# Drain of the software pipeline: the last tile's hidden quantisation done in halves one step earlier, with its transposes in other PSUM banks, and the attention gating moved up

A Trainium2 kernel in raw Bass, reviewed for correctness before it was run.

## The reference

~~~python
import numpy as np
import jax
import jax.numpy as jnp
def _softmax(x, axis=-1):
    return jax.nn.softmax(x, axis=axis)
def _gelu(x):
    return jax.nn.gelu(x, approximate=True)
def _silu(x):
    return jax.nn.silu(x)
def _sigmoid(x):
    return jax.nn.sigmoid(x)
def _layernorm(x, axis=-1, eps=1e-05):
    m = jnp.mean(x, axis=axis, keepdims=True)
    v = jnp.var(x, axis=axis, keepdims=True)
    return (x - m) / jnp.sqrt(v + eps)
def _scatter_add(tgt, idx, src, axis=0):
    return tgt.at[idx].add(src)
def _segment_sum(src, seg, n):
    return jax.ops.segment_sum(src, seg, n)
kernel_name = 'mk_seq_postln_d1_jaxref_r4_f0de2a'
def setup_inputs(seed: int=0):
    np.random.seed(seed)
    _w = jnp.asarray
    def _L0_attn_setup():
        import jax, jax.numpy as jnp
        import numpy as np
        B, T, C = (4, 512, 256)
        H = 16
        D = C // H
        EPS = 1e-05
        def _rwkv_scan(r, k, v, w):
            b, t, c = r.shape
            wh = w.reshape(H, D)
            def split(u):
                return u.reshape(b, t, H, D).transpose(1, 0, 2, 3)
            rT, kT, vT = (split(r), split(k), split(v))
            def step(state, inp):
                kt, vt, rt = inp
                state = state * wh[None, :, :, None] + kt[..., :, None] * vt[..., None, :]
                out = jnp.einsum('bhij,bhj->bhi', state, rt)
                return (state, out)
            state0 = jnp.zeros((b, H, D, D), r.dtype)
            _, outs = jax.lax.scan(step, state0, (kT, vT, rT))
            return outs.transpose(1, 0, 2, 3).reshape(b, t, c)
        key = jax.random.key(seed)
        ks = jax.random.split(key, 14)
        std = 1.0 / np.sqrt(C)
        inp = {'x': jax.random.normal(ks[0], (B, T, C), jnp.float32), 'time_decay': jax.random.uniform(ks[1], (C,), jnp.float32, -0.1, -0.01), 'time_mix_k': jax.random.uniform(ks[2], (C,), jnp.float32, -0.1, 0.1), 'time_mix_v': jax.random.uniform(ks[3], (C,), jnp.float32, -0.1, 0.1), 'time_mix_r': jax.random.uniform(ks[4], (C,), jnp.float32, -0.1, 0.1), 'time_mix_g': jax.random.uniform(ks[5], (C,), jnp.float32, -0.1, 0.1), 'W_r': jax.random.normal(ks[6], (C, C), jnp.float32) * std, 'W_k': jax.random.normal(ks[7], (C, C), jnp.float32) * std, 'W_v': jax.random.normal(ks[8], (C, C), jnp.float32) * std, 'W_g': jax.random.normal(ks[9], (C, C), jnp.float32) * std, 'W_o': jax.random.normal(ks[10], (C, C), jnp.float32) * std, 'ln_gamma': jnp.ones((C,), jnp.float32), 'ln_beta': jnp.zeros((C,), jnp.float32)}
        return inp
    _L0_attn_in = _L0_attn_setup()
    def _L0_ffn_setup():
        import jax, jax.numpy as jnp
        import numpy as np
        BLOCK = 16
        _GRID = jnp.array([0.0, 0.5, 1.0, 1.5, 2.0, 3.0, 4.0, 6.0], dtype=jnp.float32)
        _MID = jnp.array([0.25, 0.75, 1.25, 1.75, 2.5, 3.5, 5.0], dtype=jnp.float32)
        def fp4_quant_dequant(x):
            shape = x.shape
            xb = x.reshape(shape[:-1] + (shape[-1] // BLOCK, BLOCK))
            scale = jnp.max(jnp.abs(xb), axis=-1, keepdims=True) / 6.0
            scale = jnp.maximum(scale, jnp.float32(1e-12))
            xn = xb / scale
            idx = jnp.searchsorted(_MID, jnp.abs(xn))
            q = _GRID[idx] * jnp.sign(xn) * scale
            return q.reshape(shape)
        def fp4_linear(x, w):
            xq = fp4_quant_dequant(x)
            wq = fp4_quant_dequant(w)
            return jnp.einsum('bsk,nk->bsn', xq, wq)
        key = jax.random.key(seed)
        k1, k2, k3, k4 = jax.random.split(key, 4)
        H, I = (256, 704)
        x = jax.random.normal(k1, (4, 1024, H), dtype=jnp.float32)
        w_gate = jax.random.normal(k2, (I, H), dtype=jnp.float32) * 0.02
        w_up = jax.random.normal(k3, (I, H), dtype=jnp.float32) * 0.02
        w_down = jax.random.normal(k4, (H, I), dtype=jnp.float32) * 0.02
        return {'x': x, 'w_gate': w_gate, 'w_up': w_up, 'w_down': w_down}
    _L0_ffn_in = _L0_ffn_setup()
    _d = {'L0_attn_x': _L0_attn_in['x'], 'L0_attn_time_decay': _L0_attn_in['time_decay'], 'L0_attn_time_mix_k': _L0_attn_in['time_mix_k'], 'L0_attn_time_mix_v': _L0_attn_in['time_mix_v'], 'L0_attn_time_mix_r': _L0_attn_in['time_mix_r'], 'L0_attn_time_mix_g': _L0_attn_in['time_mix_g'], 'L0_attn_W_r': _L0_attn_in['W_r'], 'L0_attn_W_k': _L0_attn_in['W_k'], 'L0_attn_W_v': _L0_attn_in['W_v'], 'L0_attn_W_g': _L0_attn_in['W_g'], 'L0_attn_W_o': _L0_attn_in['W_o'], 'L0_attn_ln_gamma': _L0_attn_in['ln_gamma'], 'L0_attn_ln_beta': _L0_attn_in['ln_beta'], 'L0_ffn_w_gate': _L0_ffn_in['w_gate'], 'L0_ffn_w_up': _L0_ffn_in['w_up'], 'L0_ffn_w_down': _L0_ffn_in['w_down']}
    _x0 = _d['L0_attn_x']
    _d['L0_attn_x'] = jax.random.normal(jax.random.fold_in(jax.random.key(seed), 1), (4, 1024, 256), dtype=_x0.dtype)
    del _x0
    return _d
def reference(L0_attn_x, L0_attn_time_decay, L0_attn_time_mix_k, L0_attn_time_mix_v, L0_attn_time_mix_r, L0_attn_time_mix_g, L0_attn_W_r, L0_attn_W_k, L0_attn_W_v, L0_attn_W_g, L0_attn_W_o, L0_attn_ln_gamma, L0_attn_ln_beta, L0_ffn_w_gate, L0_ffn_w_up, L0_ffn_w_down):
    def _L0_attn_ref(x, time_decay, time_mix_k, time_mix_v, time_mix_r, time_mix_g, W_r, W_k, W_v, W_g, W_o, ln_gamma, ln_beta):
        import jax, jax.numpy as jnp
        import numpy as np
        B, T, C = (4, 512, 256)
        H = 16
        D = C // H
        EPS = 1e-05
        def _rwkv_scan(r, k, v, w):
            b, t, c = r.shape
            wh = w.reshape(H, D)
            def split(u):
                return u.reshape(b, t, H, D).transpose(1, 0, 2, 3)
            rT, kT, vT = (split(r), split(k), split(v))
            def step(state, inp):
                kt, vt, rt = inp
                state = state * wh[None, :, :, None] + kt[..., :, None] * vt[..., None, :]
                out = jnp.einsum('bhij,bhj->bhi', state, rt)
                return (state, out)
            state0 = jnp.zeros((b, H, D, D), r.dtype)
            _, outs = jax.lax.scan(step, state0, (kT, vT, rT))
            return outs.transpose(1, 0, 2, 3).reshape(b, t, c)
        xx = jnp.concatenate([x[:, 1:2, :], x[:, :-1, :]], axis=1) - x
        xk = x + xx * time_mix_k
        xv = x + xx * time_mix_v
        xr = x + xx * time_mix_r
        xg = x + xx * time_mix_g
        r = xr @ W_r.T
        k = xk @ W_k.T
        v = xv @ W_v.T
        g = jax.nn.sigmoid(xg @ W_g.T)
        w = jnp.exp(-jnp.exp(time_decay))
        attn = _rwkv_scan(r, k, v, w)
        y = attn * g @ W_o.T
        mu = jnp.mean(y, axis=-1, keepdims=True)
        var = jnp.mean(jnp.square(y - mu), axis=-1, keepdims=True)
        return (y - mu) / jnp.sqrt(var + EPS) * ln_gamma + ln_beta
    def _L0_ffn_ref(x, w_gate, w_up, w_down):
        import jax, jax.numpy as jnp
        import numpy as np
        BLOCK = 16
        _GRID = jnp.array([0.0, 0.5, 1.0, 1.5, 2.0, 3.0, 4.0, 6.0], dtype=jnp.float32)
        _MID = jnp.array([0.25, 0.75, 1.25, 1.75, 2.5, 3.5, 5.0], dtype=jnp.float32)
        def fp4_quant_dequant(x):
            shape = x.shape
            xb = x.reshape(shape[:-1] + (shape[-1] // BLOCK, BLOCK))
            scale = jnp.max(jnp.abs(xb), axis=-1, keepdims=True) / 6.0
            scale = jnp.maximum(scale, jnp.float32(1e-12))
            xn = xb / scale
            idx = jnp.searchsorted(_MID, jnp.abs(xn))
            q = _GRID[idx] * jnp.sign(xn) * scale
            return q.reshape(shape)
        def fp4_linear(x, w):
            xq = fp4_quant_dequant(x)
            wq = fp4_quant_dequant(w)
            return jnp.einsum('bsk,nk->bsn', xq, wq)
        gate = fp4_linear(x, w_gate)
        y = fp4_linear(x, w_up)
        h = jax.nn.silu(gate) * y
        return fp4_linear(h, w_down)
    x = L0_attn_x
    x = _layernorm(x + _L0_attn_ref(x, L0_attn_time_decay, L0_attn_time_mix_k, L0_attn_time_mix_v, L0_attn_time_mix_r, L0_attn_time_mix_g, L0_attn_W_r, L0_attn_W_k, L0_attn_W_v, L0_attn_W_g, L0_attn_W_o, L0_attn_ln_gamma, L0_attn_ln_beta), axis=-1)
    x = _layernorm(x + _L0_ffn_ref(x, L0_ffn_w_gate, L0_ffn_w_up, L0_ffn_w_down), axis=-1)
    return x
_drawn_inputs = setup_inputs
def setup_inputs(seed=0):
    import zlib
    import numpy as np
    out = dict(_drawn_inputs(seed))
    spreads = {'L0_attn_ln_gamma': (1.0, 0.2), 'L0_attn_ln_beta': (0.0, 0.1)}
    factors = {'L0_attn_time_decay': 5.845}
    for name, (base, spread) in spreads.items():
        noise = np.random.default_rng([zlib.crc32(name.encode()), seed]).standard_normal(out[name].shape)
        drawn = base * np.exp(spread * noise) if base else spread * noise
        out[name] = jnp.asarray(drawn.astype(out[name].dtype))
    for name, factor in factors.items():
        out[name] = (out[name] * factor).astype(out[name].dtype)
    return out
~~~

## The kernel before

This version passed the check below.

Parts that the change does not touch are left out, as marked.

~~~python
from contextlib import ExitStack
import concourse.bass as bass
from concourse import mybir
F32 = mybir.dt.float32
F32R = mybir.dt.float32r
I32 = mybir.dt.int32
ALU = mybir.AluOpType
ACT = mybir.ActivationFunctionType
AX = mybir.AxisListType
P = 128
B, T, C = 4, 1024, 256
HEADS, D = 16, 16
HID = 704
BLK = 16
KC = C // P
TPB = T // P
MID = P // 2 - 1
NH = (HID + P - 1) // P
HPAD = NH * P
HH = HID // 2
QUADS = HEADS // 4
EPS = 1e-5
TWO_UP = 0x40800000
ROUND_UP = 0x0B400000
ROUND = 1.5 * 2.0 ** 22
BELOW = 1.0 - 2.0 ** -23
R, V, G, K = range(4)
XR = 8
SAFE_DECAY = 1.0
SCAN = 6
FFN = 1
LAG_MAX = 7 + FFN
# ... lines 33 to 52 left out
        return Tile(b, (c - lag) % TPB, (c - lag) // TPB)
    return tile
def run_tiles(eng, step, looped, ahead=0, early=None):
    def whole(tile, c=None):
        step(tile)
        if early and c is not None:
            early(c)
    for c in range(TPB):
        whole(tile_at(0, c), c)
    last = B - 1 if ahead else B
    if looped:
        with eng.Fori(1, last) as b:
            for c in range(TPB):
                whole(tile_at(b, c))
    else:
        for g in range(TPB, last * TPB):
            whole(tile_at(g // TPB, g % TPB))
    for c in range((B - last) * TPB + LAG_MAX):
        whole(tile_at(last, c))
def turn_at(stage, general):
    return 0 if general else (2, 3, 4)[stage]
def draining(tile, general):
    return not general and tile(0) is None and tile(1) is None
def either_path(eng, flag, run):
    too_fast = eng.value_load(flag[0:1, 0:1], min_val=0, max_val=1)
    with eng.If(too_fast == 0):
        run(False)
    with eng.If(too_fast == 1):
        run(True)
def build(nc, x, time_decay, mix_k, mix_v, mix_r, mix_g, w_r, w_k, w_v, w_g, w_o, gamma, beta,
          w_gate, w_up, w_down, out):
    with ExitStack() as ctx:
        def sb(name, shape, dt=F32):
            return ctx.enter_context(nc.sbuf_tensor(name, shape, dt))[:]
        def sem(name):
            return ctx.enter_context(nc.semaphore(name))
        bank = [ctx.enter_context(nc.psum_tensor(f"bank{i}", [P, 512], F32))[:] for i in range(8)]
        B_T, B_PA, B_PB, B_S0, B_S1, B_O, B_GATE, B_UP = bank
        w_bank = (B_GATE, B_UP)
        s_bank = (B_PA, B_PB, B_S0, B_S1)
        ident = sb("ident", [P, P])
        block = sb("block", [P, P])
        parity = sb("parity", [P, 2])
# ... lines 96 to 179 left out
        gate_loaded, up_loaded, down_loaded = (
            sem("gate_loaded"), sem("up_loaded"), sem("down_loaded"))
        const_step = sem("const_step")
        edecay_done, decay_done = sem("edecay_done"), sem("decay_done")
        tab_step, ipow_tr, block_mm = sem("tab_step"), sem("ipow_tr"), sem("block_mm")
        w_tr, w_moved = sem("w_tr"), sem("w_moved")
        q_step = [sem(f"q_step{i}") for i in range(2)]
        q_ready = sem("q_ready")
        tabs_moved = sem("tabs_moved")
        zeroed = sem("zeroed")
        exceeds_ready, exceeds_sum, flag_ready = (sem("exceeds_ready"), sem("exceeds_sum"),
                                                  sem("flag_ready"))
        select_step, pow_reset, spread, scan_step, scan_reset, carry_reset = (
            sem("select_step"), sem("pow_reset"), sem("spread"), sem("scan_step"),
            sem("scan_reset"), sem("carry_reset"))
        x_tr, r_v_done, g_k_done, v_tr, s_done = (sem("x_tr"), sem("r_v_done"), sem("g_k_done"),
                                                 sem("v_tr"), sem("s_done"))
        o_done, u_done, wo_done, xq_tr, gu_done = (sem("o_done"), sem("u_done"), sem("wo_done"),
                                                  sem("xq_tr"), sem("gu_done"))
        h_tr, down_done = sem("h_tr"), sem("down_done")
        g_done, gate_done = sem("g_done"), sem("gate_done")
        x_moved, x_t_ready, rv_ready, v_tok_ready = (
            sem("x_moved"), sem("x_t_ready"), sem("rv_ready"), sem("v_tok_ready"))
        r_par_ready = sem("r_par_ready")
        tanh_ready, x1_ready, x_norm_ready = sem("tanh_ready"), sem("x1_ready"), sem("x_norm_ready")
        x_rstd, y_rstd = sem("x_rstd"), sem("y_rstd")
        x_mean, y_mean = sem("x_mean"), sem("y_mean")
        s_moved, sig_ready, xq_t_ready, h_t_ready = (sem("s_moved"), sem("sig_ready"),
                                                    sem("xq_t_ready"), sem("h_t_ready"))
        s_masked, gate_pow_ready, rstd_ready, rstd2_ready = (
            sem("s_masked"), sem("gate_pow_ready"), sem("rstd_ready"), sem("rstd2_ready"))
        xb_ready, state_ready, xq_ready, hq_ready = (sem("xb_ready"), sem("state_ready"),
                                                    sem("xq_ready"), sem("hq_ready"))
        shifted, mixed, kd_ready, attn_ready, s_added, s_half_ready = (
            sem("shifted"), sem("mixed"), sem("kd_ready"), sem("attn_ready"), sem("s_added"),
            sem("s_half_ready"))
        ln_step, xquant_step, hid_step, hquant_step, ln2_step = (
            sem("ln_step"), sem("xquant_step"), sem("hid_step"), sem("hquant_step"), sem("ln2_step"))
        y_ready, xq_copied = sem("y_ready"), sem("xq_copied")
        gu_hi_ready, gu_lo_ready = sem("gu_hi_ready"), sem("gu_lo_ready")
        x_in = [sem(f"x_in{i}") for i in range(XR)]
        y_stored = [sem(f"y_stored{i}") for i in range(2)]
        x_rows = x.rearrange("b (c p) f -> (b c) p f", p=P)
# ... lines 223 to 226 left out
        def kd_pair(slot, pair):
            a = kd[:, slot, 64 * pair:64 * pair + 64]
            return bass.AP(tensor=a.tensor, offset=a.offset,
                           ap=[list(a.ap[0]), [3 * D, 2], [1, D]])
        def blocks(ap, n):
            return ap.rearrange("p (a k) -> p a k", a=n)
        def per_block(ap, n):
            return ap[:, 0:n].unsqueeze(2).broadcast_to([ap.shape[0], n, BLK])
        TAIL = HID - (NH - 1) * P
# ... lines 236 to 249 left out
        def _(sp):
# ... lines 251 to 261 left out
            for i, w in enumerate([w_gate, w_up]):
                sp.dma_start(gu_in[last_rows[i], 0, NH - 1], w[full:HID, :]).then_inc(gate_loaded, 16)
            for i, w in enumerate([w_r, w_v, w_g, w_k, w_o]):
                sp.dma_start(w_in[:, i], w.rearrange("(m p) c -> p m c", p=P)).then_inc(w_loaded, 16)
# ... lines 266 to 281 left out
            for i in range(2):
                sp.wait_ge(y_stored[i], 16 * B * TPB // 2 + 1)
        @blk.gpsimd
        def _(pool):
# ... lines 286 to 288 left out
            g.memset(minus, -1.0).then_inc(const_step, 1)
            pool.wait_ge(const_step, 3)
            g.affine_select(out=ident, in_=ones, compare_op=ALU.is_equal, fill=0.0, base=0,
                            pattern=[[-1, P]], channel_multiplier=1).then_inc(const_step, 1)
            g.affine_select(out=block, in_=ones, compare_op=ALU.is_ge, fill=0.0, base=0,
                            pattern=[[-D, P // D], [0, D]], channel_multiplier=1
                            ).then_inc(const_step, 1)
            pool.wait_ge(const_step, 5)
            g.affine_select(out=block, in_=block, compare_op=ALU.is_ge, fill=0.0, base=D - 1,
                            pattern=[[D, P // D], [0, D]], channel_multiplier=-1
# ... lines 299 to 303 left out
            def rstd_of(t, i, general):
                wait(pool, ln_step if i < 2 else ln2_step, t.count(LN if i < 2 else LN2,
                                                                  (3, 8, 4)[i]))
                if i:
                    wait(pool, x1_ready if i == 1 else y_ready, t.count(1, 0))
                g.tensor_tensor(rstd[:, i:i + 1], veps[:, i:i + 1], neg_half, ALU.pow
                                ).then_inc((rstd_ready, x_rstd, y_rstd)[i], 1)
                if i:
                    ready = x_norm_ready if i == 1 else rstd2_ready
                    wait(pool, (rstd_ready, x_rstd, y_rstd)[i], t.count(1, 1))
                    if general:
                        g.tensor_tensor(nmr[:, i:i + 1], mv[:, i, 0:1], rstd[:, i:i + 1], ALU.mult
                                        ).then_inc((rstd_ready, x_mean, y_mean)[i], 1)
                        wait(pool, (rstd_ready, x_mean, y_mean)[i], t.count(1, 1))
                        g.tensor_tensor(nmr[:, i:i + 1], nmr[:, i:i + 1], minus, ALU.mult
                                        ).then_inc(ready, 1)
                    else:
                        g.tensor_scalar(nmr[:, i:i + 1], mv[:, i, 0:1], rstd[:, i:i + 1], -1.0,
                                        ALU.mult, ALU.mult).then_inc(ready, 1)
            def mask(t, q):
                wait(pool, s_moved, t.count(QUADS, q + 1))
                a = scores[:, t.c % 2, 4 * q:4 * q + 4, :]
                g.affine_select(out=a, in_=a, compare_op=ALU.is_ge, fill=0.0, base=0,
                                pattern=[[0, 4], [1, P]], channel_multiplier=-1
                                ).then_inc(s_masked, 1)
            def scale_x(t, general):
                if t is not None:
                    wait(pool, xquant_step, t.count(QN, QN))
                    wait(pool, xq_tr, t.count(1, 1 - (2 if general else TPB)))
                    nb = C // BLK
                    g.tensor_tensor(blocks(xq[:, t.c], nb), blocks(x_grid, nb),
                                    per_block(x_scale, nb), ALU.mult).then_inc(xq_ready, 1)
            def step(tile, general):
                ffn = 0 if general else FFN
                t = None if general else tile(3)
                if t is not None:
                    wait(pool, mixed, t.count(4, 12))
                    mask(t, 0)
                    mask(t, 1)
# ... lines 343 to 345 left out
                if t is not None:
                    wait(pool, x_t_ready, t.count(1, 1))
                    wait(pool, mixed, t.count(4, -4))
                    g.tensor_tensor(shift[:, t.c % 2], x_t[:, t.c % 2, :, 0:P],
                                    x_t[:, t.c % 2, :, 1:P + 1], ALU.subtract).then_inc(shifted, 1)
                    if not general and t.b == 0 and 1 <= t.c <= 4:
                        for n in range(2 * t.c - 2, min(2 * t.c, len(pieces))):
                            dequantize(n)
                        if t.c == 4:
                            pad_hidden()
                t = tile(4)
                if t is not None:
                    if t.first():
                        pool.wait_ge(norm_loaded, 16 * 2)
                    wait(pool, x_in[t.c], t.affine(16, 16))
                    wait(pool, ln_step, t.count(LN, 5 - 2 * LN))
                    g.tensor_tensor(xb[:, t.c % 2], x_tok[:, t.c], beta_b, ALU.add
                                    ).then_inc(xb_ready, 1)
                t = tile(4)
                if t is not None:
                    rstd_of(t, 0, general)
                drain = draining(tile, general)
                t = tile(7 + ffn)
                if t is not None and not drain:
                    rstd_of(t, 2, general)
                t = tile(6 + ffn)
                if t is not None:
                    wait(pool, hquant_step, t.count(QN, QN))
                    wait(pool, h_tr, t.count(1, -1))
                    nb = HID // BLK
                    g.tensor_tensor(blocks(hq[:, t.c % 2, 0:HID], nb), blocks(h_grid, nb),
                                    per_block(h_scale, nb), ALU.mult).then_inc(hq_ready, 1)
                t = tile(7 + ffn)
                if t is not None and drain:
                    rstd_of(t, 2, general)
                t = tile(4)
                if t is not None:
                    rstd_of(t, 1, general)
                if not general:
                    scale_x(tile(5), general)
                if general:
                    scale_x(tile(4), general)
            def dequantize(n):
                w = pieces[n]
                rows, cols = w.shape
                a = q_grid[0:rows, n % 2, 0:cols]
                pool.wait_ge(q_step[n % 2], QN * (n // 2 + 1))
                nb = cols // BLK
                g.tensor_tensor(blocks(w, nb), blocks(a, nb),
                                per_block(q_scale[0:rows, n % 4], nb), ALU.mult).then_inc(q_ready, 1)
            def pad_hidden():
                pool.wait_ge(q_ready, len(pieces))
                g.memset(hq[:, :, HID:HPAD], 0.0).then_inc(zeroed, 1)
                pool.wait_ge(zeroed, 3)
            def early(c):
                if c == 0:
                    for n in range(len(pieces)):
                        dequantize(n)
                    pad_hidden()
            pool.wait_ge(zeroed, 2)
            def run(general):
                if general:
                    pool.wait_ge(tab_step, TAB)
                    g.memset(half_pow, 0.5).then_inc(pow_reset, 1)
                run_tiles(pool, lambda tile: step(tile, general), general,
                          early=early if general else None)
            pool.wait_ge(flag_ready, 2)
            either_path(pool, flag, run)
        @blk.scalar
        def _(act):
# ... lines 416 to 422 left out
            def move_x(t):
# ... lines 424 to 428 left out
                prev = x_t[:, t.c % 2, :, 2:3] if t.c == 0 else x_t[:, (t.c + 1) % 2, :, P:P + 1]
                s.copy(x_t[:, t.c % 2, :, 0:1], prev).then_inc(x_t_ready, 1)
            move_x(Tile(0, 0))
            s.activation(idle[:, 8:9], td[:, 0:1], ACT.Silu)
            act.wait_ge(ipow_tr, 1)
            s.copy(ipow, B_O[:, 0:C]).then_inc(tabs_moved, 1)
            act.wait_ge(block_mm, 1)
            for p in range(4):
# ... lines 437 to 440 left out
            for i in range(5):
                act.wait_ge(w_tr, i + 1)
                s.copy(proj_t[:, i].rearrange("p k c -> p (k c)"), w_bank[i % 2]).then_inc(w_moved, 1)
            def move_gate_up(m, k):
                for i, (lo, hi) in enumerate(((0, 512), (512, HID))):
                    n = 5 + 4 * m + 2 * k + i
                    act.wait_ge(w_tr, n + 1)
                    cols = slice(m * HID + lo, m * HID + hi)
                    s.copy(gu_hi[:, k, cols], w_bank[n % 2][:, 0:hi - lo]).then_inc(gu_hi_ready, 1)
                    s.copy(gu_full[:, m, k, lo:hi], w_bank[n % 2][:, 0:hi - lo]).then_inc(w_moved, 1)
            def move_down(half):
                for j in range(half * NH // 2, (half + 1) * NH // 2):
                    act.wait_ge(w_tr, 13 + j + 1)
                    rows = min(P, HID - j * P)
                    s.copy(down_t[0:rows, j], w_bank[(13 + j) % 2][0:rows, 0:C]).then_inc(w_moved, 1)
            def turned(tile, half):
                t = tile(0)
                if t is None or t.b != 0:
# ... lines 459 to 470 left out
            def score(t, q):
                wait(act, s_done, t.count(QUADS, q + 1))
                wait(act, o_done, t.count(1, -1))
                src = s_bank[q].rearrange("p (h n) -> p h n", h=4)
                s.copy(scores[:, t.c % 2, 4 * q:4 * q + 4, :], src).then_inc(s_moved, 1)
            def gate(t, i):
                wait(act, gate_done, t.count(2, i + 1))
                wait(act, hid_step, t.count(2, i - 1))
                s.activation(sig_h[:, i], B_GATE[:, 0:HH], ACT.Silu).then_inc(sig_ready, 1)
            def normalised(dst, src, i, sem):
                s.activation(dst, src, ACT.Identity, bias=nmr[:, i:i + 1], scale=rstd[:, i:i + 1]
# ... lines 482 to 488 left out
            def output(t):
                if t is not None:
                    wait(act, rstd2_ready, t.count(1, 1))
                    wait(act, y_stored[t.c % 2], t.affine(16 * TPB // 2, 16 * (t.c // 2) + 1))
                    normalised(y_out[:, t.c % 2], u2, 2, y_ready)
            def step(tile, general):
# ... lines 495 to 509 left out
                if t is not None:
                    wait(act, r_v_done, t.count(1, 1))
                    wait(act, o_used, t.count(1, -3))
                    s.copy(rv[:, t.c % 4].rearrange("p a k n -> p (a k n)"), B_PA).then_inc(rv_ready, 1)
                    if not general:
                        wait(act, s_done, t.count(QUADS, -QUADS))
# ... lines 516 to 522 left out
                drain = draining(tile, general)
                if not drain:
                    output(tile(7 + ffn))
                t = None if general else tile(2)
                if t is not None:
                    score(t, 0)
                    score(t, 1)
                t = tile(5 + ffn)
                if t is not None:
                    gate(t, 0)
                t = None if general else tile(2)
                if t is not None:
                    score(t, 2)
                    score(t, 3)
                t = tile(5 + ffn)
                if t is not None and drain:
                    gate(t, 1)
                t = tile(6 + ffn)
                if t is not None:
                    wait(act, h_tr, t.count(1, 1))
                    wait(act, down_done, t.count(1, -1))
                    s.copy(hq_t[:, t.c % 2, 0:4], B_PA.rearrange("p (h n) -> p h n", h=4)
                           ).then_inc(h_t_ready, 1)
                    s.copy(hq_t[:, t.c % 2, 4:6], B_PB[:, 0:256].rearrange("p (h n) -> p h n", h=2)
                           ).then_inc(h_t_ready, 1)
                t = tile(1)
                if t is not None:
                    wait(act, v_tr, t.count(1, 1))
                    wait(act, u_used, t.count(1, -3))
                    s.copy(v_tok[:, t.c % 4], B_T[:, 0:C]).then_inc(v_tok_ready, 1)
                t = tile(4)
                if t is not None:
                    wait(act, x_norm_ready, t.count(1, 1))
                    wait(act, ln_step, t.count(LN, LN))
                    wait(act, ln2_step, t.count(LN2, 1 - x_slots * LN2))
                    wait(act, xquant_step, t.count(QN, 4 - x_slots * QN))
                    normalised(x1[:, t.c], u, 1, x1_ready)
                t = tile(5 + ffn)
                if t is not None and not drain:
                    gate(t, 1)
                if drain:
                    output(tile(7 + ffn))
                if not general:
                    turned(tile, 1)
            act.wait_ge(flag_ready, 2)
# ... lines 568 to 571 left out
        def _(pe):
# ... lines 573 to 606 left out
            def turn_gate_up(m, k):
                pe.wait_ge(q_ready, (3, 5)[m])
                for i, (lo, hi) in enumerate(((0, 4), (4, NH))):
# ... lines 610 to 615 left out
                    mm.then_inc(w_tr, 1)
            def turn_down(half):
                pe.wait_ge(q_ready, len(pieces))
                for j in range(half * NH // 2, (half + 1) * NH // 2):
# ... lines 620 to 625 left out
                    mm.then_inc(w_tr, 1)
            def turn(tile, half):
                t = tile(0)
                if t is None or t.b != 0:
# ... lines 630 to 634 left out
            def early(c, general):
                if general and c == 0:
# ... lines 637 to 639 left out
                    for half in range(2):
                        turn_down(half)
                    pe.wait_ge(w_moved, 13 + NH)
                    pe.wait_ge(gu_lo_ready, 4)
            pe.wait_ge(w_moved, 5)
# ... lines 645 to 696 left out
            def gate_up(t, i):
                if i == 0:
                    if t.first():
                        pe.wait_ge(w_moved, 13 + NH)
                        pe.wait_ge(gu_lo_ready, 4)
                    wait(pe, xq_t_ready, t.count(1, 1))
                for b, o in ((B_GATE, 0), (B_UP, HID)):
                    if b is B_GATE:
                        wait(pe, sig_ready, t.count(2, i))
                    else:
                        wait(pe, hid_step, t.count(2, i))
                    parts = [(x, w, k) for x, w in ((xq_hi, gu_hi), (xq_hi, gu_lo), (xq_lo, gu_hi))
                             for k in range(KC)]
# ... lines 710 to 760 left out
            def project_out(t, general):
                if t is not None:
                    wait(pe, attn_ready, t.count(1, 1))
                    wait(pe, ln_step, t.count(LN, 4 - LN))
                    if not general:
                        wait(pe, s_moved, t.count(QUADS, QUADS + 3))
                    for k in range(KC):
                        mm = t_.matmul(B_S0[:, 0:C], attn[:, t.c % 2, k], proj_t[:, 4, k],
                                       start=(k == 0), stop=(k == KC - 1))
                    mm.then_inc(wo_done, 1)
            def transpose_xq(t, ffn):
                if t is not None:
                    wait(pe, xq_ready, t.count(1, 1))
                    wait(pe, v_tok_ready, t.count(1, 4 + ffn))
                    wait(pe, xq_t_ready, t.count(1, 0))
                    wait(pe, x_moved, t.count(1, 6 + ffn))
                    for k in range(KC):
                        mm = t_.transpose(B_T[:, k * P:(k + 1) * P],
                                          xq[:, t.c, k * P:(k + 1) * P], ident)
                    mm.then_inc(xq_tr, 1)
            def transpose_h(t, ffn, general):
                if t is not None:
                    wait(pe, hq_ready, t.count(1, 1))
                    wait(pe, rv_ready, t.count(1, 6 + ffn))
                    if not general:
                        wait(pe, r_par_ready, t.count(2, 12 + 2 * ffn))
                        wait(pe, s_moved, t.count(QUADS, (4 + ffn) * QUADS + 2))
                    wait(pe, tanh_ready, t.count(1, 6 + ffn))
                    wait(pe, kd_ready, t.count(1, 6 + ffn))
                    wait(pe, ln2_step, t.count(LN2, 1 - LN2))
                    for j in range(NH):
                        b = B_PA if j < 4 else B_PB
                        mm = t_.transpose(b[:, (j % 4) * P:(j % 4 + 1) * P],
                                          hq[:, t.c % 2, j * P:(j + 1) * P], ident)
                    mm.then_inc(h_tr, 1)
            def project_down(t):
                if t is not None:
                    for j in range(NH):
                        if j in (0, 4):
                            wait(pe, h_t_ready, t.count(2, 1 + j // 4))
                        mm = t_.matmul(B_PA[:, 0:C], hq_t[:, t.c % 2, j], down_t[:, j],
                                       start=(j == 0), stop=(j == NH - 1))
                    mm.then_inc(down_done, 1)
# ... lines 804 to 872 left out
        def _(dve):
# ... lines 874 to 947 left out
            def low_parts(m):
                dve.wait_ge(w_moved, 9 + 4 * m)
                for k in range(KC):
                    cols = slice(m * HID, (m + 1) * HID)
                    v.tensor_tensor(gu_lo[:, k, cols], gu_full[:, m, k],
                                    gu_hi[:, k, cols].bitcast(F32), ALU.subtract
                                    ).then_inc(gu_lo_ready, 1)
            def weights(c, first=0, last=QN):
                for k in range(first, last):
                    for n in range(2 * c, min(2 * c + 2, len(pieces))):
# ... lines 958 to 977 left out
            def scan_heads(t):
# ... lines 979 to 981 left out
                for hf in range(KC):
# ... lines 983 to 985 left out
                    with dve.Fori(0, D) as j:
# ... lines 987 to 994 left out
                        v.tensor_tensor(scan_kv, kd[:, t.c % 4, hf * P:(hf + 1) * P], B_S0[:, 0:P],
                                        ALU.mult).then_inc(scan_step, 1)
                        dve.wait_ge(scan_step, done + SCAN * j + 3)
                        settle_dve(3)
# ... lines 999 to 1008 left out
            def step(tile, general):
# ... lines 1010 to 1013 left out
                def mix_of(i):
                    if t0 is None:
                        return
                    if i == (R if general else G):
                        wait(dve, shifted, t0.count(1, 1))
                        wait(dve, r_v_done, t0.count(1, -1))
                        wait(dve, g_k_done, t0.count(1, -1))
                    for k in range(KC):
                        ins = v.scalar_tensor_tensor(
                            mix[:, t0.c % 2, i, k], shift[:, t0.c % 2, k], mu[:, i, k:k + 1],
                            x_t[:, t0.c % 2, k, 1:P + 1], ALU.mult, ALU.add)
                    ins.then_inc(mixed, 1)
                def xgrid(k):
                    if tx is None:
                        return
                    if k == 0:
                        wait(dve, x1_ready, tx.count(1, 1))
                        wait(dve, xq_ready, tx.count(1, 0))
                    grid(k, x1[:, tx.c], x_grid, C // BLK, x_scale, x_inv, x_mag, xquant_step,
                         lambda i: tx.count(QN, i))
                def hgrid(k):
                    if t6 is None:
                        return
                    if k == 0:
                        wait(dve, hid_step, t6.count(2, 2))
                        wait(dve, hq_ready, t6.count(1, 0))
                    grid(k, hid, h_grid, HID // BLK, h_scale, h_inv, h_mag, hquant_step,
                         lambda i: t6.count(QN, i))
                def norm1(k):
                    if t4 is not None:
                        if k == 0:
                            wait(dve, wo_done, t4.count(1, 1))
                        norm(k, B_S0[:, 0:C], 0, ln_step, t4, 1)
                def norm2(k):
                    if t4 is not None:
                        if k == 0:
                            wait(dve, ln_step, t4.count(LN, 5))
                        norm(k, u, 1, ln_step, t4, 6)
                def norm3(k):
                    if t7 is not None:
                        if k == 0:
                            wait(dve, ln2_step, t7.count(LN2, 1))
                        norm(k, u2, 2, ln2_step, t7, 2)
                def gated(i):
                    if t5 is None:
                        return
                    if i == 0:
                        wait(dve, hquant_step, t5.count(QN, 0))
                    wait(dve, gu_done, t5.count(2, i + 1))
                    wait(dve, sig_ready, t5.count(2, i + 1))
                    v.tensor_tensor(hid[:, i * HH:(i + 1) * HH], sig_h[:, i], B_UP[:, 0:HH], ALU.mult
                                    ).then_inc(hid_step, 1)
                if t4 is not None and general:
                    scan_heads(t4)
# ... lines 1068 to 1075 left out
                def gate_power():
# ... lines 1077 to 1082 left out
                    v.scalar_tensor_tensor(gate_pow[:, t1.c % 4], sig_g[:, t1.c % 2], 1.0, half_pow,
                                           ALU.add, ALU.mult).then_inc(gate_pow_ready, 1)
                def add_x1():
                    if t7 is not None:
                        wait(dve, down_done, t7.count(1, 1))
                        wait(dve, y_ready, t7.count(1, 0))
                        v.tensor_tensor(u2, B_PA[:, 0:C], x1[:, t7.c], ALU.add).then_inc(ln2_step, 1)
                def low_x():
                    if t5 is not None:
                        wait(dve, xq_copied, t5.count(1, 1))
                        wait(dve, gu_done, t5.count(2, -2))
                        v.tensor_tensor(xq_lo[:, t5.c % 2],
                                        B_T[:, 0:C].rearrange("p (k n) -> p k n", k=KC),
                                        xq_hi[:, t5.c % 2].bitcast(F32), ALU.subtract
                                        ).then_inc(xq_t_ready, 1)
                def centred():
                    if t4 is not None:
                        v.scalar_tensor_tensor(u1, B_S0[:, 0:C], mv[:, 0, 0:1], gamma_b,
                                               ALU.subtract, ALU.mult).then_inc(ln_step, 1)
                def residual():
                    if t4 is not None:
# ... lines 1104 to 1109 left out
                moves = t3 is not None and t3.c != TPB - 1 and not general
                def gate_heads():
                    if t3 is not None:
                        wait(dve, o_done, t3.count(1, 1))
# ... lines 1114 to 1116 left out
                        v.tensor_tensor(attn[:, t3.c % 2],
                                        B_O[:, 0:256].rearrange("p (k n) -> p k n", k=KC),
                                        gate_pow[:, t3.c % 4], ALU.mult).then_inc(attn_ready, 1)
                def next_state(i):
                    if not moves:
                        return
                    nt = t3.c + 1
                    if i == 0:
                        part = B_O[:, 256:256 + 4 * D].rearrange("p (k n) -> p k n", k=KC)
                        wait(dve, state_ready, t3.affine(TPB - 1, t3.c))
                        if t3.c == 0:
                            v.tensor_copy(s_part, part).then_inc(s_added, 1)
                        else:
                            v.tensor_tensor(s_part, part, state[:, t3.c % 2], ALU.add
                                            ).then_inc(s_added, 1)
                    elif i == 1:
                        wait(dve, s_added, t3.affine(TPB - 1, t3.c + 1))
                        v.tensor_tensor(s_half, s_part, half_decay, ALU.mult).then_inc(s_half_ready, 1)
                    else:
                        wait(dve, s_half_ready, t3.affine(TPB - 1, t3.c + 1))
                        v.tensor_tensor(state[:, nt % 2], s_half, half_decay, ALU.mult
                                        ).then_inc(state_ready, 1)
                def keys():
                    if t1 is not None:
                        wait(dve, g_k_done, t1.count(1, 1))
                        wait(dve, tanh_ready, t1.count(1, 1))
                        wait(dve, attn_ready if general else u_done, t1.count(1, -3))
                        if general:
                            v.tensor_copy(kd[:, t1.c % 4, 0:C], B_PB[:, C:2 * C]).then_inc(kd_ready, 1)
                        else:
                            v.tensor_tensor(heads(kd[:, t1.c % 4]),
                                            B_PB[:, C:2 * C].rearrange("p (a b i) -> p a b i", b=2, i=D),
                                            ipow.rearrange("p (a b i) -> p a b i", b=2, i=D), ALU.mult
                                            ).then_inc(kd_ready, 1)
                if draining(tile, general):
                    if t2 is not None:
                        add_x1()
                    hgrid(0)
                    norm1(0)
                    hgrid(1)
                    norm1(1)
                    hgrid(2)
                    norm1(2)
                    centred()
                    low_x()
                    hgrid(3)
                    residual()
                    hgrid(4)
                    if t2 is None:
                        add_x1()
                    norm2(0)
                    hgrid(5)
                    norm3(0)
                    norm2(1)
                    hgrid(6)
                    norm3(1)
                    norm2(2)
                    norm3(2)
                    gate_heads()
                    next_state(0)
                    gated(0)
                    xgrid(0)
                    next_state(1)
                    xgrid(1)
                    next_state(2)
                    for k in range(2, QN):
                        xgrid(k)
                    gated(1)
                    return
                if general:
                    for k in range(3):
                        hgrid(k)
                    add_x1()
                    for k in range(3):
                        norm3(k)
                        norm1(k)
                    low_x()
                    centred()
                    hgrid(3)
                    hgrid(4)
                    residual()
                    keys()
                    gate_power()
                    hgrid(5)
                    norm2(0)
                    hgrid(6)
                    norm2(1)
                    norm2(2)
                    gated(0)
                    for i in (R, V, G, K):
# ... lines 1207 to 1292 left out
_INS = ["L0_attn_x", "L0_attn_time_decay", "L0_attn_time_mix_k", "L0_attn_time_mix_v",
# ... lines 1294 to 1296 left out
_OUTS = [((B, T, C), "float32")]
def kernel(**inputs):
# ... lines 1299 to 1304 left out
    for name in _INS:
        a = _np.ascontiguousarray(inputs[name])
        arrays[f"in_{name}_dram"] = a
        args.append(nc.dram_tensor(f"in_{name}_dram", a.shape, _mybir.dt.from_np(a.dtype), kind="ExternalInput").ap())
    for i, (shape, dtype) in enumerate(_OUTS):
        dt = _mybir.dt.from_np(_np.dtype(dtype))
        args.append(nc.dram_tensor(f"out_{i}_dram", shape, dt, kind="ExternalOutput").ap())
# ... lines 1312 to 1316 left out
~~~

## The change

The change shortens the tail of the fast path. For the final tile, the hidden activations are quantised in two halves of 352 columns, each directly after the gating that produces it, instead of one step later as a whole. GpSimd scales each half, and TensorE transposes into `B_S0` and `B_S1`, which are idle by then, so the transposes need not wait for `B_PA` and `B_PB`. In the drain steps `gate_heads` also runs earlier, so that the next output projection can start sooner.

~~~diff
--- before.py
+++ after.py
@@ -70,8 +70,10 @@
     for c in range((B - last) * TPB + LAG_MAX):
         whole(tile_at(last, c))
 def turn_at(stage, general):
     return 0 if general else (2, 3, 4)[stage]
+def is_last(t):
+    return t is not None and isinstance(t.b, int) and t.b == B - 1 and t.c == TPB - 1
 def draining(tile, general):
     return not general and tile(0) is None and tile(1) is None
 def either_path(eng, flag, run):
     too_fast = eng.value_load(flag[0:1, 0:1], min_val=0, max_val=1)
@@ -197,8 +199,10 @@
         o_done, u_done, wo_done, xq_tr, gu_done = (sem("o_done"), sem("u_done"), sem("wo_done"),
                                                   sem("xq_tr"), sem("gu_done"))
         h_tr, down_done = sem("h_tr"), sem("down_done")
         g_done, gate_done = sem("g_done"), sem("gate_done")
+        last_step = [sem(f"last_step{i}") for i in range(2)]
+        last_ready = sem("last_ready")
         x_moved, x_t_ready, rv_ready, v_tok_ready = (
             sem("x_moved"), sem("x_t_ready"), sem("rv_ready"), sem("v_tok_ready"))
         r_par_ready = sem("r_par_ready")
         tanh_ready, x1_ready, x_norm_ready = sem("tanh_ready"), sem("x1_ready"), sem("x_norm_ready")
@@ -368,17 +372,27 @@
                 t = tile(7 + ffn)
                 if t is not None and not drain:
                     rstd_of(t, 2, general)
                 t = tile(6 + ffn)
-                if t is not None:
+                if t is not None and not (is_last(t) and drain):
                     wait(pool, hquant_step, t.count(QN, QN))
                     wait(pool, h_tr, t.count(1, -1))
                     nb = HID // BLK
                     g.tensor_tensor(blocks(hq[:, t.c % 2, 0:HID], nb), blocks(h_grid, nb),
                                     per_block(h_scale, nb), ALU.mult).then_inc(hq_ready, 1)
                 t = tile(7 + ffn)
                 if t is not None and drain:
                     rstd_of(t, 2, general)
+                t = tile(5 + ffn)
+                if is_last(t) and drain:
+                    wait(pool, h_tr, t.count(1, -1))
+                    nb = HH // BLK
+                    for half in range(2):
+                        pool.wait_ge(last_step[half], QN)
+                        part = slice(half * HH, (half + 1) * HH)
+                        g.tensor_tensor(blocks(hq[:, t.c % 2, part], nb), blocks(h_grid[:, part], nb),
+                                        per_block(h_scale[:, half * nb:(half + 1) * nb], nb), ALU.mult
+                                        ).then_inc(last_ready, 1)
                 t = tile(4)
                 if t is not None:
                     rstd_of(t, 1, general)
                 if not general:
@@ -540,11 +554,12 @@
                 t = tile(6 + ffn)
                 if t is not None:
                     wait(act, h_tr, t.count(1, 1))
                     wait(act, down_done, t.count(1, -1))
-                    s.copy(hq_t[:, t.c % 2, 0:4], B_PA.rearrange("p (h n) -> p h n", h=4)
+                    b0, b1 = (B_S0, B_S1) if is_last(t) and drain else (B_PA, B_PB)
+                    s.copy(hq_t[:, t.c % 2, 0:4], b0.rearrange("p (h n) -> p h n", h=4)
                            ).then_inc(h_t_ready, 1)
-                    s.copy(hq_t[:, t.c % 2, 4:6], B_PB[:, 0:256].rearrange("p (h n) -> p h n", h=2)
+                    s.copy(hq_t[:, t.c % 2, 4:6], b1[:, 0:256].rearrange("p (h n) -> p h n", h=2)
                            ).then_inc(h_t_ready, 1)
                 t = tile(1)
                 if t is not None:
                     wait(act, v_tr, t.count(1, 1))
@@ -778,9 +793,17 @@
                         mm = t_.transpose(B_T[:, k * P:(k + 1) * P],
                                           xq[:, t.c, k * P:(k + 1) * P], ident)
                     mm.then_inc(xq_tr, 1)
             def transpose_h(t, ffn, general):
-                if t is not None:
+                if is_last(t) and not general:
+                    for j in range(NH):
+                        if j in (0, 2):
+                            pe.wait_ge(last_ready, 1 + j // 2)
+                        b = B_S0 if j < 4 else B_S1
+                        mm = t_.transpose(b[:, (j % 4) * P:(j % 4 + 1) * P],
+                                          hq[:, t.c % 2, j * P:(j + 1) * P], ident)
+                    mm.then_inc(h_tr, 1)
+                elif t is not None:
                     wait(pe, hq_ready, t.count(1, 1))
                     wait(pe, rv_ready, t.count(1, 6 + ffn))
                     if not general:
                         wait(pe, r_par_ready, t.count(2, 12 + 2 * ffn))
@@ -1031,15 +1054,28 @@
                         wait(dve, xq_ready, tx.count(1, 0))
                     grid(k, x1[:, tx.c], x_grid, C // BLK, x_scale, x_inv, x_mag, xquant_step,
                          lambda i: tx.count(QN, i))
                 def hgrid(k):
-                    if t6 is None:
+                    if t6 is None or is_last(t6) and not general:
                         return
                     if k == 0:
                         wait(dve, hid_step, t6.count(2, 2))
                         wait(dve, hq_ready, t6.count(1, 0))
                     grid(k, hid, h_grid, HID // BLK, h_scale, h_inv, h_mag, hquant_step,
                          lambda i: t6.count(QN, i))
+                def last_grid(half):
+                    t = t5
+                    if not is_last(t):
+                        return
+                    part = slice(half * HH, (half + 1) * HH)
+                    nb = HH // BLK
+                    of = slice(half * nb, (half + 1) * nb)
+                    for k in range(QN):
+                        if k == 0:
+                            wait(dve, hid_step, t.count(2, half + 1))
+                            wait(dve, hq_ready, t.count(1, 0))
+                        grid(k, hid[:, part], h_grid[:, part], nb, h_scale[:, of], h_inv[:, of],
+                             h_mag[:, part], last_step[half], lambda i: i)
                 def norm1(k):
                     if t4 is not None:
                         if k == 0:
                             wait(dve, wo_done, t4.count(1, 1))
@@ -1160,8 +1196,9 @@
                     centred()
                     low_x()
                     hgrid(3)
                     residual()
+                    gate_heads()
                     hgrid(4)
                     if t2 is None:
                         add_x1()
                     norm2(0)
@@ -1171,18 +1208,19 @@
                     hgrid(6)
                     norm3(1)
                     norm2(2)
                     norm3(2)
-                    gate_heads()
                     next_state(0)
                     gated(0)
+                    last_grid(0)
                     xgrid(0)
                     next_state(1)
                     xgrid(1)
                     next_state(2)
                     for k in range(2, QN):
                         xgrid(k)
                     gated(1)
+                    last_grid(1)
                     return
                 if general:
                     for k in range(3):
                         hgrid(k)
~~~

## The check

The check is the build for the chip, then a run in the instruction-level simulator with its race detector on. The run must end, and the outputs must be finite and agree with the reference within bounds. The ways it can end:

A. it passes
B. a data race: two accesses to the same memory (SBUF, PSUM or DRAM) that nothing orders, a PSUM bank conflict among them
C. a semaphore race: a wait that different increments can meet, or an increment or clear that is not ordered with a wait and can change what the wait sees
D. deadlock or hang: instructions wait on each other for ever, whether the build finds the cycle, the simulator stops, or the run times out
E. NaN or inf turns up in an output or on the way
F. wrong values: finite, but they differ from the reference by more than the check allows
G. a read of memory that was never written or still holds another tile's data, or an access out of bounds
H. the build refuses the kernel: no space, an operand or instruction that the hardware rules do not allow, or a check of the builder such as low-precision accumulation
I. the chip stops the program with an error

## The review, before the run

**Steps.** With `FFN = 1`, the final tile is number 31 (b=3, c=7). At lag 6 it falls in final step c=5, and at lag 7 in c=6. `draining` is true in both. The general path never drains, and `transpose_h` and `hgrid` test `not general`, so that path is unchanged. `is_last` assumes that `t.b` already includes the carry passed to `Tile`; that class is not shown.

**`B_PA` across tiles 30 and 31 (least trust).**
- `project_down` still writes `B_PA[:, 0:C]` for every tile, and its only wait is `h_t_ready`.
- `add_x1` reads `B_PA[:, 0:C]` on VectorE at lag 8, so tile 30 is read in step c=6.
- The read of tile 30 was ordered before the overwrite for tile 31 by `wait(pe, ln2_step, t.count(LN2, 1 - LN2))` in `transpose_h`. For tile 31 that is 30·LN2 + 1, which is tile 30's `add_x1`.
- The new branch waits only for `last_ready`. Moving the transposes to `B_S0`/`B_S1` removes their need for that wait, but not the need of `project_down` behind them.

Other paths that could order the two:
- `last_ready` comes from `last_step`, which VectorE raises in step c=5. `add_x1(30)` follows `last_grid(1)` in VectorE's program. Before, `hgrid(31)` ended after `add_x1(30)`, so even `hq_ready` implied it; that is gone too.
- ScalarE's copy of tile 31 waits for `h_tr` = 32 and `down_done` = 31. `down_done` shows that tile 30's product was written, not that it was read.
- GpSimd waits for tile 30's `ln2_step` in `rstd_of(30, 2)` in step c=6, after both `last_ready` increments. ScalarE's `output(30)` follows its copies for tile 31.
- Projections and scores that might make TensorE wait have no tile left at c=6.

No visible path leads from the VectorE read to the TensorE write of the same bank and partitions. In time, the read probably finishes first, because the write needs a GpSimd multiply, transposes and ScalarE copies. That is timing, not order. The Trainium skill's page on PSUM says the hardware does not arbitrate such an overlap and asks for semaphores by bank and quadrant.

**`B_S0`, `B_S1`.** The last earlier reads are `centred` (tile 31, c=3) and `score(31, 3)`. `ln_step` → `rstd_of` → `x1_ready` → xq → gate/up → `hid_step` → `last_step` orders the first. `s_moved` and the masks order the second. Safe.

**Halves.** 352 = 22·16, so no quantisation block is split. Transposes j=0,1 read columns 0–255, inside half 0. j=2 reads 256–383, and it waits for `last_ready` 2. The padding 704–767 stays zero. Values are unchanged.

**SBUF reuse.** `gated(0)` waits for `hquant_step` = 31·QN, so `hid` and the grid scratch are free. `last_grid` waits for `hq_ready` = 31, so GpSimd has finished with `h_grid` and `h_scale`. GpSimd waits for `h_tr` = 30, so `hq` slot 1 (tile 29) is free. Safe.

**Counts.** `hq_ready` ends at 31 and `hquant_step` at 31·QN; no visible wait needs more. `last_step[i]` reaches QN, `last_ready` 2 and `h_tr` 32. Each new semaphore has one incrementing engine.

**Moved `gate_heads`.** It now waits for `o_done` before `hgrid(4)`. This would hang if TensorE issued that product after `transpose_h` of lag 7. TensorE's step is not shown. The masks come early in GpSimd's step, so an early product is plausible. `norm1(0)` still precedes it, which covers reuse of `attn`.

**Progress at c=5.** `gated(1)` needs the second gate/up product, which needs `gated(0)` and the first Silu, neither of which waits for `last_grid`. No cycle there.

A 0.13, B 0.71, C 0.02, D 0.09, E 0.01, F 0.02, G 0.01, H 0.01, I 0.00

Forecast: B

## The result

The version failed with a data race.

~~~text
PsumBankConflict: PSUM bank conflict (core 0): PE WRITE(bank1) and the earlier DVE READ(bank1) both use PSUM bank 1, partitions 0-31, and nothing orders them: the earlier instruction is DVE instruction #1526 and engine PE is only synchronized with DVE instructions through #1525. Two engines may not access one 2048-byte PSUM bank within the same 32-partition quadrant at the same time, reads included and whether or not their bytes overlap (here partitions 0-127 on DVE and 0-127 on PE): the bank is one single-ported RAM per partition and the hardware does not arbitrate. On trn2 the NEFF runs to completion and NRT reports TRAINIUM_NC_ERROR_TYPE_PSUM_COLLISION (NRT_EXEC_COMPLETED_WITH_ERR, code 1004), a colliding read can return corrupted data and a colliding Activation or DVE write is mostly dropped; measured for every pairing of a PE write, an Activation read or write and a DVE read or write in one block, clean across quadrants and across banks. Order the two with a semaphore wait, or put them on different banks. (neuron-cc's scheduler fences such pairs, in a pass concourse does not run; Tile serializes the accesses to each PSUM bank.)
Prior Instruction I-14700 : DVE TensorTensor wait:S[y_ready]>=30 out=[dt.float32@late_down_set+1024:[[1408, 128], [1, 256]]] in=[dt.float32@bank1_set:[[512, 128], [1, 256]], dt.float32@x1_set+1536:[[2048, 128], [1, 256]]] op=AluOpType.add  update:S[ln2_step]++1
Current Instruction I-9215 :  PE Matmult wait:S[h_t_ready]>=63 out=[dt.float32@bank1_set:[[512, 128], [1, 256]]] in=[dt.float32@down_t_set:[[1536, 128], [1, 256]], dt.float32@hq_t_set+768:[[1536, 128], [1, 128]]] start_tensor_calc=True stop_tensor_calc=False tile_size=(128, 128) tile_position=(0, 0) 
~~~

## The repair

A later version passed the same check. Against the failing version:

~~~diff
--- before.py
+++ after.py
@@ -812,18 +812,19 @@
                     wait(pe, kd_ready, t.count(1, 6 + ffn))
                     wait(pe, ln2_step, t.count(LN2, 1 - LN2))
                     for j in range(NH):
                         b = B_PA if j < 4 else B_PB
                         mm = t_.transpose(b[:, (j % 4) * P:(j % 4 + 1) * P],
                                           hq[:, t.c % 2, j * P:(j + 1) * P], ident)
                     mm.then_inc(h_tr, 1)
             def project_down(t):
                 if t is not None:
+                    wait(pe, ln2_step, t.count(LN2, 1 - LN2))
                     for j in range(NH):
                         if j in (0, 4):
                             wait(pe, h_t_ready, t.count(2, 1 + j // 4))
                         mm = t_.matmul(B_PA[:, 0:C], hq_t[:, t.c % 2, j], down_t[:, j],
                                        start=(j == 0), stop=(j == NH - 1))
                     mm.then_inc(down_done, 1)
             def spread_heads(t):
                 for hf in range(KC):
                     with pe.Fori(0, D) as j:
~~~

## Why

**The bank.** The unpacking `B_T, B_PA, B_PB, B_S0, B_S1, B_O, B_GATE, B_UP = bank` makes bank 1 `B_PA`.

**The read.** The VectorE TensorTensor waits for `y_ready>=30`, adds bank 1 to `x1_set+1536` and increments `ln2_step`. That is `add_x1`. `t7.count(1, 0)` equal to 30 gives tile 30, and 1536/256 = slot 6 gives c=6, which agrees.

**The write.** The TensorE Matmult waits for `h_t_ready>=63` and starts an accumulation in bank 1. That is `project_down` with j=0, because 2·31 + 1 = 63 gives tile 31. `hq_t_set+768` is slot 1, as c=7 requires.

**What ordered the pair before.** Each tile's down projection goes into `B_PA[:, 0:C]`, and `add_x1` of the same tile reads it. `project_down` itself waited only for `h_t_ready`. It relied on `transpose_h`, earlier on the same engine, which had `wait(pe, ln2_step, t.count(LN2, 1 - LN2))`. For tile 31 that is 30·LN2 + 1, the increment made by `add_x1` of tile 30.

A second cover existed. `hgrid(5)` and `hgrid(6)` of tile 31 came after `add_x1()` of tile 30 in the drain step, so `hq_ready` also implied that the read was done.

**What the change removed.** For the last tile, `transpose_h` takes a new branch that writes `B_S0` and `B_S1` and waits only for `last_ready`. The transposes no longer touch `B_PA`, so their own need for `ln2_step` is gone, but the projection still writes `B_PA`.

The second cover goes as well. `hgrid` returns early for this tile, and `last_grid(0)` and `last_grid(1)` run one step sooner, in final step c=5. `add_x1` of tile 30 runs in c=6, after `last_grid(1)` in VectorE's program.

What TensorE learns about VectorE through `last_step` and `last_ready` therefore ends at the end of `last_grid(1)`. In c=6 the printed drain code issues no VectorE instruction in front of `add_x1`. This fits the tool's statement that TensorE is synchronised through #1525 while the read is #1526.

ScalarE does not close the gap. Its copies for tile 31 wait for `h_tr` and `down_done`; the latter, `t.count(1, -1)` = 30, says that the products through tile 29 were written, and nothing about the read of tile 30's.

**The repair.** One line at the head of `project_down` restores `wait(pe, ln2_step, t.count(LN2, 1 - LN2))`. TensorE now holds tile 31's first matmul until `add_x1` of tile 30 has completed. For every other tile, `transpose_h` has already made the same wait, so the line adds nothing there.

It is a cure: the wait is on the reader's own completion increment, and it stands at the instruction that overwrites the bank. It adds no cycle, since `add_x1` of tile 30 needs `down_done` = 31 and `y_ready` = 30, and tile 31's projection produces neither.

The repair leaves the halves, the bank choice in ScalarE's copies, the `last_step` and `last_ready` counts and the moved `gate_heads()` as they were, and that version passed. They did not need correcting.

**Not settled.** The runs do not show whether the two accesses would have overlapped in time, or how the outputs of the failing version would have compared.

## On a chip

It could do harm: the Trainium skill's page on PSUM says that a TensorE write and a VectorE read in one bank and quadrant at once are not arbitrated, that the run ends with error 1004, and that the read can return wrong data. By the code, a write that overtook the read would also replace tile 30's down projection with tile 31's. The write has a GpSimd multiply, transposes and ScalarE copies ahead of it, so the read is likely to finish first, though nothing makes it do so; no chip run is shown.

## The review in hindsight

The review was right and named the exact pair: `project_down` of tile 31 writing `B_PA` against `add_x1` of tile 30 reading it. The deciding step was: "Moving the transposes to `B_S0`/`B_S1` removes their need for that wait, but not the need of `project_down` behind them." It had worked the lost wait out as 30·LN2 + 1, and then went through the other engines for a substitute path. It noticed that `hq_ready` had given a second cover, and that ScalarE's wait on `down_done` does not prove the read.

It kept "probably finishes first" apart from "ordered", which is the distinction the tool draws. Its other open worry, a hang from the moved `gate_heads()`, did not come true: the repaired version keeps that move and passed. One count is off: the review gives ScalarE's wait as `down_done` = 31, tile 30's product, but `t.count(1, -1)` for tile 31 is 30, which reaches only tile 29's. The conclusion stands, since the true wait proves even less.

## What to carry to other kernels

When an instruction is moved to another buffer and its waits are dropped, check which later instructions on the same engine relied on those waits. A wait can protect a write further down the program as well as the one it stands in front of. Put the wait for a buffer's last reader next to the instruction that overwrites the buffer, as the repair does. When work is moved earlier on an engine, look again at every semaphore that used to imply the instructions it has now overtaken.
